# A change to a kernel

A Trainium2 kernel in raw Bass. Each change is traced through the code before it is run; then its result is given, and at the end why.

## The inputs

From the reference program:

~~~python
kernel_name = 'mk_prb_d1_jaxref_r4_b561d4'
_drawn_inputs = setup_inputs
def setup_inputs(seed: int=0):
    np.random.seed(seed)
    _w = jnp.asarray
    def _L0_attn_setup():
        import jax, jax.numpy as jnp
        import numpy as np
        D_MODEL = 512
        NUM_HEADS = 16
        DK = D_MODEL // NUM_HEADS
        key = jax.random.key(seed)
        kx, kq, kk, kv, ko = jax.random.split(key, 5)
        s = 1.0 / np.sqrt(D_MODEL)
        return {'x': jax.random.normal(kx, (4, 512, D_MODEL), dtype=jnp.float32), 'Wq': jax.random.normal(kq, (D_MODEL, D_MODEL), dtype=jnp.float32) * s, 'Wk': jax.random.normal(kk, (D_MODEL, D_MODEL), dtype=jnp.float32) * s, 'Wv': jax.random.normal(kv, (D_MODEL, D_MODEL), dtype=jnp.float32) * s, 'Wo': jax.random.normal(ko, (D_MODEL, D_MODEL), dtype=jnp.float32) * s}
    _L0_attn_in = _L0_attn_setup()
    def _L0_ffn_setup():
        import jax, jax.numpy as jnp
        import numpy as np
        B, S, H, I = (1, 64, 512, 1536)
        def _quantized_matmul(x, w, scale):
            wq = w.astype(jnp.float8_e4m3fn).astype(x.dtype)
            y = jnp.einsum('bsi,io->bso', x, wq)
            return y * scale
        key = jax.random.key(seed)
        ks = jax.random.split(key, 7)
        return {'x': jax.random.normal(ks[0], (B, S, H), dtype=jnp.float32), 'gate_w': jax.random.normal(ks[1], (H, I), dtype=jnp.float32) * 0.02, 'up_w': jax.random.normal(ks[2], (H, I), dtype=jnp.float32) * 0.02, 'down_w': jax.random.normal(ks[3], (I, H), dtype=jnp.float32) * 0.02, 'gate_scale': jax.random.uniform(ks[4], (I,), dtype=jnp.float32, minval=0.5, maxval=1.5), 'up_scale': jax.random.uniform(ks[5], (I,), dtype=jnp.float32, minval=0.5, maxval=1.5), 'down_scale': jax.random.uniform(ks[6], (H,), dtype=jnp.float32, minval=0.5, maxval=1.5)}
    _L0_ffn_in = _L0_ffn_setup()
    _d = {'L0_attn_x': _L0_attn_in['x'], 'L0_attn_Wq': _L0_attn_in['Wq'], 'L0_attn_Wk': _L0_attn_in['Wk'], 'L0_attn_Wv': _L0_attn_in['Wv'], 'L0_attn_Wo': _L0_attn_in['Wo'], 'L0_ffn_gate_w': _L0_ffn_in['gate_w'], 'L0_ffn_up_w': _L0_ffn_in['up_w'], 'L0_ffn_down_w': _L0_ffn_in['down_w'], 'L0_ffn_gate_scale': _L0_ffn_in['gate_scale'], 'L0_ffn_up_scale': _L0_ffn_in['up_scale'], 'L0_ffn_down_scale': _L0_ffn_in['down_scale']}
    _x0 = _d['L0_attn_x']
    _d['L0_attn_x'] = jax.random.normal(jax.random.fold_in(jax.random.key(seed), 1), (4, 1024, 512), dtype=_x0.dtype)
    del _x0
    return _d
def setup_inputs(seed=0):
    import zlib
    import numpy as np
    out = dict(_drawn_inputs(seed))
    spreads = {}
    factors = {}
    for name, (base, spread) in spreads.items():
        noise = np.random.default_rng([zlib.crc32(name.encode()), seed]).standard_normal(out[name].shape)
        drawn = base * np.exp(spread * noise) if base else spread * noise
        out[name] = jnp.asarray(drawn.astype(out[name].dtype))
    for name, factor in factors.items():
        out[name] = (out[name] * factor).astype(out[name].dtype)
    return out
~~~

## The kernel

This version passes the check below. Parts that the changes do not touch are left out, as marked.

~~~python
# ... lines 1 to 4 stand in the diff
F16 = mybir.dt.float16
I32 = mybir.dt.int32
U32 = mybir.dt.uint32
ALU = mybir.AluOpType
ACT = mybir.ActivationFunctionType
AX = mybir.AxisListType
RMAX = bass.bass_isa.ReduceOp.max
ds = bass.ds
P = 128
B, S, D = 4, 1024, 512
H, DK = 16, 32
INNER = 1536
KC = D // P
FC = INNER // P
NH = B * H
TILE = 512
NT = B * S // TILE
NB = TILE // P
QB = S // P
VE = 2 * DK + 2
VN = 2 * DK + 1
HI, LO = 0, 1
# ... lines 27 to 31 left out
MSCALE = 1024.0
MASKED = -3.0e38
HEADS_PER_IT = 4
NIT = NH // HEADS_PER_IT
LAG = S // (2 * P)
FT = 2 * P
# ... lines 38 to 43 stand in the diff
           [(0, 512, 512)], [(1, 512, 512)], [(2, 512, 512)], [(3, 512, 512)],
           [(4, 512, 512)], [(5, 640, 384), (7, 896, 128)]]
NM, NE = len(M_UNITS), len(E_UNITS)
# ... lines 47 to 50 left out
        at = u * 512
# ... lines 52 to 62 left out
M_STEP = {1: (0, 1), 2: (2,), 3: (3,), 4: (4,), 5: (5, 6), 6: (7, 8), 7: (9, 10), 8: (11,)}
# ... lines 64 to 67 left out
DOWN_PIECES = 6
# ... lines 69 to 84 left out
def wait(eng, sem, value):
    if isinstance(value, int) and value <= 0:
        return
    eng.wait_ge(sem, value)
def wait_apart(eng, sem, value, counted):
# ... lines 90 to 99 stand in the diff
    gate_v = gate_w.rearrange("(k p) (h f) -> k h p f", p=P, h=2)
    up_v = up_w.rearrange("(k p) (h f) -> k h p f", p=P, h=2)
    down_v = down_w.rearrange("(c p) (t o) -> t p c o", p=P, o=DCOL)
    with ExitStack() as ctx:
        def sb(name, shape, dt):
            return ctx.enter_context(nc.sbuf_tensor(name, shape, dt))
        def sem(name):
            return ctx.enter_context(nc.semaphore(name))
# ... lines 108 to 123 left out
        nt1 = sb("nt1", [P, NB], F32)
# ... lines 125 to 131 stand in the diff
        bound = sb("bound", [P, 4], F32)
        gs = sb("gs", [P, FC], F32)
        us = sb("us", [P, FC], F32)
# ... lines 135 to 140 left out
        ones_set = sem("ones_set")
# ... lines 142 to 160 left out
        qk_stored = [sem(f"qk_stored{i}") for i in range(4)]
        v_stored = sem("v_stored")
        xt_stored = sem("xt_stored")
        round_link = sem("round_link")
        rounded = sem("rounded")
        ffmax_done = sem("ffmax_done")
# ... lines 167 to 172 stand in the diff
        def over_tiles(eng, tile):
# ... lines 174 to 178 left out
            for i in range(2):
# ... lines 180 to 185 stand in the diff
                for i, src in enumerate((gate_v, up_v)):
                    sp.dma_start(raw[:, i:i + 1, :],
                                 src[ds(t // 2, 1), ds(t % 2, 1)].rearrange("k h p f -> p (k h) f")
                                 ).then_inc(ffw_loaded, 16)
                sp.dma_start(raw[:, 2, :].rearrange("p (c o) -> p c o", c=FC),
                             down_v[ds(t, 1)].rearrange("a p c o -> p (a c) o")).then_inc(ffw_loaded, 16)
# ... lines 192 to 199 left out
            gate_s, up_s, down_s = scales
            with nc.allow_non_contiguous_dma(reason="two vectors of 1536 scales"):
                sp.dma_start(gs[:, :], gate_s.rearrange("(c p) -> p c", p=P)).then_inc(small_loaded, 16)
                sp.dma_start(us[:, :], up_s.rearrange("(c p) -> p c", p=P)).then_inc(small_loaded, 16)
# ... lines 204 to 209 stand in the diff
                    sp.dma_start(xn_dram[ds(2 * t + half, 1)].rearrange("a p w k t -> p (a w k) t"),
# ... lines 211 to 216 stand in the diff
                    sp.dma_start(dst[ds(t // 2, 1), ds(t % 2, 1), c % 4].rearrange("b u p w t -> p (b u w) t"),
                                 qk_st[c % 4][:, :, :]).then_inc(qk_stored[c % 4], 16)
                    if c == (6 if isinstance(t, int) and t == 0 else 3) and not (isinstance(t, int) and t >= NT - 2):
                        load_x(t + 2)
                sp.wait_ge(lo_done, 12 * t + 12)
                vdst = v_dram.rearrange("(b h) p (u k) e -> b u p h (k e)", b=B, u=2)
# ... lines 223 to 229 stand in the diff
                sp.wait_ge(qk_stored[i], 16 * 2 * NT)
            sp.wait_ge(v_stored, 16 * NT)
            sp.wait_ge(xt_stored, 16 * 2 * NT)
        @block.gpsimd
        def _(pool):
            nc.gpsimd.memset(ident[:, :], 0.0).then_inc(ident_zero, 1)
            pool.wait_ge(ident_zero, 1)
# ... lines 237 to 242 stand in the diff
                nc.gpsimd.tensor_tensor(x_part[:, LO, :, :], xn[:, :, :], x_part[:, HI, :, :],
                                        ALU.subtract).then_inc(xlo_done, 1)
# ... lines 245 to 260 left out
        def _(act):
# ... lines 262 to 304 left out
        def _(dve):
# ... lines 306 to 356 left out
            def weights_low(m):
                dve.wait_ge(w_hi_done, m + 1)
                nc.vector.scalar_tensor_tensor(w_part[m % 2][:, LO, :, :].rearrange("p c k -> p (c k)"),
                                               w_raw[m][:, :, :].rearrange("p c k -> p (c k)"), w_inv[:, m:m + 1],
                                               w_part[m % 2][:, HI, :, :].rearrange("p c k -> p (c k)"),
                                               ALU.mult, ALU.subtract).then_inc(w_lo_done, 1)
            def copy_x(t, par):
                for n in (1, 3):
# ... lines 365 to 370 stand in the diff
            weights_low(0)
# ... lines 372 to 375 left out
            weights_power(1)
# ... lines 377 to 386 stand in the diff
                nc.vector.tensor_scalar(mag, mag, 2.0 ** -6, 2.0 ** 119, ALU.max, ALU.mult).then_inc(round_link, 1)
                dve.wait_ge(round_link, n + 2)
                nc.vector.scalar_tensor_tensor(part, mag, 1.5 * 2.0 ** -99, part, ALU.mult, ALU.add
                                               ).then_inc(round_link, 1)
# ... lines 391 to 400 stand in the diff
                dve.wait_ge(small_loaded, 48)
                nc.vector.tensor_reduce(ff4[:, 0:2], ff_max[:, :, :], AX.X, ALU.max)
                nc.vector.tensor_reduce(ff4[:, 2:3], gs[:, :], AX.X, ALU.max, apply_absolute_value=True)
                nc.vector.tensor_reduce(ff4[:, 3:4], us[:, :], AX.X, ALU.max,
                                        apply_absolute_value=True).then_inc(ffmax_done, 1)
                dve.wait_ge(ffg_done, 1)
                step(nc.vector.tensor_scalar(bound[:, 0:2], ff4g[:, 0:2], 2.0 ** -9, 1.125 * D, ALU.add, ALU.mult), 4)
                step(nc.vector.tensor_tensor(bound[:, 0:2], bound[:, 0:2], ff4g[:, 2:4], ALU.mult), 5)
                step(nc.vector.tensor_tensor(bound[:, 2:3], bound[:, 0:1], bound[:, 1:2], ALU.mult), 6)
                step(nc.vector.tensor_scalar(bound[:, 2:3], bound[:, 2:3], 2.0 ** -50, 2.0 ** 100, ALU.max, ALU.min), 7)
                step(nc.vector.tensor_scalar(bound[:, 2:3].bitcast(U32), bound[:, 2:3].bitcast(U32), EXP_BITS, None,
                                             ALU.bitwise_and), 8)
                step(nc.vector.reciprocal(bound[:, 3:4], bound[:, 2:3]), 9)
                step(nc.vector.tensor_scalar(bound[:, 3:4], bound[:, 3:4], 2.0 ** 13, None, ALU.mult), 10)
                step(nc.vector.tensor_scalar(bound[:, 2:3], bound[:, 2:3], 2.0 ** -14, None, ALU.mult), 11)
                nc.vector.tensor_scalar(half_gs[:, :], gs[:, :], 0.5, None, ALU.mult)
                nc.vector.scalar_tensor_tensor(c_ff[:, :], gs[:, :], bound[:, 3:4], us[:, :], ALU.mult, ALU.mult)
                step(nc.vector.tensor_scalar(ds_row[:, :], ds_row[:, :], bound[:, 2:3], None, ALU.mult), 12)
# ... lines 419 to 422 left out
            first_tile = {0: ("max 2",), 1: ("power 2",), 3: ("low 2",), 4: ("statistics",), 5: ("factor",),
                          6: ("normalise",), 7: ("round 0",), 8: ("round 1",), 9: ("round 2",)}
            second_tile = {0: ("statistics",), 1: ("factor",), 2: ("normalise", "max 3"), 3: ("power 3",),
# ... lines 426 to 434 stand in the diff
                    if peeled and t == c == 0:
                        weights_low(1)
                    dve.wait_ge(hi_done, 12 * t + c + 1)
                    src = bank[2 + c % 4][:, :]
                    if c < 8:
                        nc.vector.tensor_tensor(qk_st[c % 4][:, LO, :], src, qk_st[c % 4][:, HI, :],
                                                ALU.subtract).then_inc(lo_done, 1)
# ... lines 442 to 445 left out
                    for what in plan.get(c, ()):
                        name, _, m = what.partition(" ")
                        if name == "max":
                            weights_max(int(m))
                        elif name == "power":
                            weights_power(int(m))
                            if m == "3":
# ... lines 453 to 466 stand in the diff
            def fill(n, part, signal):
                dst = pair_of_pieces(n)
# ... lines 469 to 490 left out
            def tile(t, par):
                for c in range(12):
# ... lines 493 to 510 left out
                            first = False
# ... lines 512 to 521 stand in the diff
    out_v = out.rearrange("b (i p) d -> (b i) p d", p=P)
    with ExitStack() as ctx:
        def sb(name, shape, dt):
# ... lines 525 to 540 stand in the diff
        attn = sb("attn", [P, 2, QB, D], F32)
        a_part = sb("a_part", [P, 2, D], F16)
# ... lines 543 to 549 left out
        res = sb("res", [P, QB, D], F32)
        o_sb = [sb(f"o_sb{i}", [P, D], F32) for i in range(2)]
# ... lines 552 to 571 stand in the diff
        p_hi = sem("p_hi")
# ... lines 573 to 592 left out
        dve_waits = sem("dve_waits")
        pool_waits = sem("pool_waits")
        block = ctx.enter_context(nc.Block())
        def over_iterations(eng, step):
            step(0, False)
            with eng.Fori(1, LAG) as it:
# ... lines 599 to 612 stand in the diff
            s, u = k // NE, k % NE
            at = slice(u * 512, (u + 1) * 512)
            eng.wait_ge(p_hi, STEPS * it + k + 1)
            ops.tensor_tensor(probs[s % 2][:, LO, at], p32[k % RING][:, :], probs[s % 2][:, HI, at],
                              ALU.subtract).then_inc(signal, 1)
# ... lines 618 to 624 left out
        def _(sp):
# ... lines 626 to 655 stand in the diff
            def store_out(b, i, r):
                sp.wait_ge(o_ready, 2 * r + i + 1)
                sp.dma_start(out_v[ds(b, 1)].rearrange("a p d -> p (a d)"), o_sb[i][:, :]).then_inc(out_stored[i], 16)
# ... lines 659 to 662 left out
            for i in range(2):
                sp.wait_ge(out_stored[i], 16 * (NIT + 1))
                sp.wait_ge(row_loaded[i], 16 * (NIT + (i == 0)))
            for i in range(4):
                sp.wait_ge(q_loaded[i], 96 * (NIT + (i < 3)))
                sp.wait_ge(v_loaded[i], 16 * (NIT + (i < 2)))
# ... lines 669 to 679 stand in the diff
                pool.wait_ge(xb_loaded, 16 * (t + 1))
                nc.gpsimd.tensor_tensor(at, ff_out[:, :], at, ALU.add).then_inc(res_done, 1)
            def low_of_attention(i, r, part, rows):
                pool.wait_ge(split_link, 2 * r + i + 1)
                nc.gpsimd.tensor_tensor(part[:, LO, :], rows, part[:, HI, :], ALU.subtract).then_inc(split_done, 1)
# ... lines 685 to 688 left out
            def iteration(it, with_out):
                for s in range(HEADS_PER_IT):
                    for u in range(NE):
                        if u in DIAGONAL:
# ... lines 693 to 697 left out
                            nc.gpsimd.affine_select(out=at, in_=at, compare_op=ALU.is_ge, fill=0.0, base=0,
                                                    pattern=[[0, blocks], [1, P]], channel_multiplier=-1
# ... lines 700 to 720 left out
        def _(act):
# ... lines 722 to 776 left out
            act.wait_ge(o_done, 2 * NH)
            with act.Fori(NIT - LAG, NIT) as r:
                for i in range(2):
                    act.wait_ge(turn_mm, 2 * r + i - 1)
# ... lines 781 to 818 stand in the diff
                nc.vector.tensor_copy(o_low[:, :, :], o_half[:, :, 0:DK])
                nc.vector.reciprocal(rsum[:, :], o_half[:, :, 2 * DK]).then_inc(o_link, 1)
                dve.wait_ge(o_link, 4 * n + 2 * half + 1)
                nc.vector.tensor_tensor(o_sum[:, :, :], o_half[:, :, DK:2 * DK], o_low[:, :, :],
                                        ALU.add).then_inc(o_link, 1)
                dve.wait_ge(o_link, 4 * n + 2 * half + 2)
                blocks = slice(half * QB // 2, (half + 1) * QB // 2)
                dst = attn[:, ds(batch % 2, 1), blocks, ds(head * DK, DK)].rearrange("p a i d -> p (a i) d")
# ... lines 827 to 834 left out
            def add_output(i, r, src=misc):
                dve.wait_ge(op_mm, 2 * r + i + 1)
                dve.wait_ge(out_stored[i], 16 * (r + 1))
                blk = (r % 4) * 2 + i
# ... lines 839 to 845 left out
            def swiglu(f, t):
                g = FC * t + f
                dve.wait_ge(tanh_done, g + 1)
                wait(dve, fu_done, g)
                nc.vector.scalar_tensor_tensor(ga[:, :], th[f % 2][:, :], 1.0, ff_bank[f % 2][:, 0:FT],
                                               ALU.add, ALU.mult).then_inc(ga_done, 1)
                dve.wait_ge(ga_done, g + 1)
# ... lines 853 to 881 stand in the diff
                            add_output(ADD_OUT_STEP[k], it - LAG)
                        if k in ADD_DOWN_STEP and not isinstance(it, int):
# ... lines 884 to 903 left out
                last_iteration(r, True)
# ... lines 905 to 921 stand in the diff
                at = 0
# ... lines 923 to 965 left out
            def turn_attention(i, r, out=misc, src=a_part):
                pe.wait_ge(split_done, 2 * r + i + 1)
                dst = out[:, :].bitcast(F16).rearrange("p (w k t) -> p w k t", w=2, k=KC)
# ... lines 969 to 973 left out
            def project(i, piece, r, out=misc, src=a_t):
# ... lines 975 to 977 left out
                for m, (ap, wp, kc) in list(enumerate(products))[piece * 4:piece * 4 + 4]:
                    mm = nc.tensor.matmul(out[:, :], src[:, ap, kc, :], wo_t[:, wp, kc, :],
                                          start=(m == 0), stop=(m == len(products) - 1))
# ... lines 981 to 991 stand in the diff
                for s in range(HEADS_PER_IT):
                    n = 4 * it + s
                    for u in range(NE):
                        k = s * NE + u
                        if u == 0:
                            pe.wait_ge(row_loaded[s], 16 * (it + 1))
# ... lines 998 to 1004 stand in the diff
                            for i in PV_STEP.get(u, ()):
                                values(n - 1, (s + 3) % 4, i)
                        if k in ROW_STEP:
                            if s in (0, 1) and not first:
                                pe.wait_ge(dn_link, 2 * it - 1 + s)
                            elif s in (2, 3) and with_out:
# ... lines 1011 to 1017 stand in the diff
                                    pe.wait_ge(mt_copied, 4 * it + 1 + i)
# ... lines 1019 to 1045 left out
            def last_iteration(r, more):
                last_turn(1, r)
                last_project(0, r)
# ... lines 1049 to 1055 stand in the diff
            last_iteration(NIT - 1, False)
def build(nc, x, wq, wk, wv, wo, gate_w, up_w, down_w, gate_s, up_s, down_s, out):
    q_dram = nc.dram_tensor("q_parts", (2, NH, DK, S), F16, kind="Internal").ap()
    k_dram = nc.dram_tensor("k_parts", (2, NH, DK, S), F16, kind="Internal").ap()
    v_dram = nc.dram_tensor("v_parts", (NH, P, QB, VE), F16, kind="Internal").ap()
    xn_dram = nc.dram_tensor("xn_parts", (NIT, P, 2, KC, FT), F16, kind="Internal").ap()
# ... lines 1062 to 1076 stand in the diff
    import numpy as _np
    import concourse.bacc as _bacc
# ... lines 1079 to 1082 left out
    for name in _INS:
        a = _np.ascontiguousarray(inputs[name])
        arrays[f"in_{name}"] = a
        args.append(nc.dram_tensor(f"in_{name}", a.shape, _mybir.dt.from_np(a.dtype), kind="ExternalInput").ap())
    args.append(nc.dram_tensor("out_0", (B, S, D), F32, kind="ExternalOutput").ap())
# ... lines 1088 to 1090 left out
~~~

## The check

Each version is built for the chip and then run in the instruction-level simulator with its race detector on. The run must end, and the outputs must be finite and agree with the reference within bounds. A version can fail by a data race, a semaphore race, a deadlock, NaN or inf, wrong values, a read of memory that it has not written, or a refusal by the build. The simulator fills memory that was never written with NaN and refuses most reads of bytes that still belong to an earlier tile.

## Change 1, to the kernel above

~~~diff
--- before.py
+++ after.py
@@ -1,4 +1,5 @@
 from contextlib import ExitStack
+from types import SimpleNamespace
 import concourse.bass as bass
 from concourse import mybir
 F32 = mybir.dt.float32
@@ -38,6 +39,9 @@
 WEIGHTS_SPLIT = {(0, 2): (2,), (1, 3): (3,)}
 WEIGHTS_COPIED = {(0, 3): (1,), (0, 5): (2,), (1, 8): (3,)}
 X_TURNED = 10
+HEADS_LOADED = {(NT - 2, 0): 0, (NT - 2, 6): 1, (NT - 1, 2): 2}
+EARLY_MAXIMA = ({c: (2 * (c - 2), 2 * (c - 2) + 1) for c in range(2, 8)},
+                {c: (2 * (c - 5), 2 * (c - 5) + 1) for c in range(5, 11)})
 M_UNITS = ([(i, 0, (i + 1) * P, i) for i in range(4)]
            + [u for i in range(4, 8) for u in ((i, 0, 512, i), (i, 512, (i + 1) * P - 512, i + 4))])
 E_UNITS = [[(0, 0, 512)], [(1, 128, 384), (3, 384, 128)], [(2, 256, 256), (6, 768, 256)],
@@ -90,10 +94,63 @@
     eng.wait_ge(sem, value)
     if not isinstance(value, int):
         eng.sem_inc(counted, 1)
-def prepare(nc, x, weights, ffn, scales, q_dram, k_dram, v_dram, xn_dram, keep, bank):
+def load_head(sp, rows, n, i):
+    for dst, dram, parts in ((rows.q_st[i], rows.q_dram, (HI, LO, HI)), (rows.k_st[i], rows.k_dram, (HI, HI, LO))):
+        for r, w in enumerate(parts):
+            sp.dma_start(dst[r * DK:(r + 1) * DK, :], dram[w, ds(n, 1)].rearrange("a d t -> (a d) t")
+                         ).then_inc(rows.q_loaded[i], 16)
+def load_v(sp, rows, n, i):
+    sp.dma_start(rows.v_sb[i][:, :, :], rows.v_dram[ds(n, 1)].rearrange("a p k e -> p (a k) e")
+                 ).then_inc(rows.v_loaded[i], 16)
+def store_row(sp, rows, i, m):
+    sp.wait_ge(rows.mt_copied, m)
+    sp.dma_start(rows.q_st[i][3 * DK:3 * DK + 2, :], rows.m_row[i % 2][:, :]).then_inc(rows.row_loaded[i], 16)
+def maxima_scores(nc, pe, rows, banks, m, i, units):
+    part = slice(0, 3 * DK)
+    for u in units:
+        blk, k0, w, _ = M_UNITS[u]
+        wait(pe, rows.m_red, NM * m + u + 1 - len(banks))
+        nc.tensor.matmul(banks[u % len(banks)][:, 0:w], rows.q_st[i][part, blk * P:(blk + 1) * P],
+                         rows.k_st[i][part, k0:k0 + w], start=True, stop=True).then_inc(rows.m_mm, 1)
+def row_maxima(nc, dve, rows, banks, m, units, counted):
+    for u in units:
+        i, k0, w, col = M_UNITS[u]
+        if u == 0 and not (isinstance(m, int) and m == 0):
+            wait_apart(dve, rows.m_link, 3 * m, counted)
+        if len(banks) > 2:
+            wait(dve, rows.m_red, NM * m + u - 1)
+        src = banks[u % len(banks)][:, 0:w]
+        if k0 + w == (i + 1) * P:
+            wait_apart(dve, rows.m_mm, NM * m + u + 1, counted)
+            ins = nc.vector.tensor_tensor_reduce(
+                out=rows.junk[u % 2][:, 0:w], in0=src, in1=rows.mask[:, 512 - w:512], scale=1.0, scalar=MASKED,
+                op0=ALU.add, op1=ALU.max, accum_out=rows.mx[:, col:col + 1])
+        else:
+            dve.wait_ge(rows.m_mm, NM * m + u + 1)
+            ins = nc.vector.tensor_reduce(rows.mx[:, col:col + 1], src, AX.X, ALU.max)
+        ins.then_inc(rows.m_red, 1)
+def split_maxima(nc, dve, rows, m):
+    mx, m_part = rows.mx, rows.m_part
+    dve.wait_ge(rows.m_red, NM * (m + 1))
+    nc.vector.tensor_tensor(mx[:, 4:8], mx[:, 4:8], mx[:, 8:12], ALU.max).then_inc(rows.m_link, 1)
+    dve.wait_ge(rows.m_link, 3 * m + 1)
+    wait(dve, rows.mt_mm, m)
+    nc.vector.tensor_scalar(m_part[:, 0:8], mx[:, 0:8], -1.0 / MSCALE, None, ALU.mult).then_inc(rows.m_link, 1)
+    dve.wait_ge(rows.m_link, 3 * m + 2)
+    nc.vector.scalar_tensor_tensor(m_part[:, 8:16], mx[:, 0:8], -1.0 / MSCALE, m_part[:, 0:8],
+                                   ALU.mult, ALU.subtract).then_inc(rows.m_link, 1)
+def turn_maxima(nc, pe, rows, misc, ident, m):
+    pe.wait_ge(rows.m_link, 3 * (m + 1))
+    nc.tensor.transpose(misc[0:16, 0:P // 2].bitcast(F16), rows.m_part[:, :], ident[:, :]).then_inc(rows.mt_mm, 1)
+def copy_row(nc, dve, rows, misc, m, i, last_use):
+    dve.wait_ge(rows.mt_mm, m + 1)
+    wait(dve, rows.row_loaded[(i + 2) % 4], 16 * last_use)
+    nc.vector.tensor_copy(rows.m_row[i % 2][:, :], misc[0:16, 0:P // 2].bitcast(F16)).then_inc(rows.mt_copied, 1)
+def prepare(nc, x, weights, ffn, scales, xn_dram, keep, rows, bank):
     wo_t, wg8, wu8, wd8, ident, s_exp, c_out, half_gs, c_ff, ds_row = (
         keep[n] for n in ("wo_t", "wg8", "wu8", "wd8", "ident", "s_exp", "c_out", "half_gs", "c_ff", "ds_row"))
     gate_w, up_w, down_w = ffn
+    q_dram, k_dram, v_dram = rows.q_dram, rows.k_dram, rows.v_dram
     x_v = x.rearrange("b (u k p) d -> (b u) p k d", k=NB, p=P)
     GC = INNER // 2
     DCOL = D // NT
@@ -125,7 +182,7 @@
         qk_st = [sb(f"qk_st{i}", [P, 2, TILE], F16) for i in range(4)]
         v_st = sb("v_st", [P, H, NB, VE], F16)
         raw = sb("raw", [P, 3, GC], F32)
-        cmag = sb("cmag", [P, 3, GC], F32)
+        cmag = sb("cmag", [P, GC], F32)
         ff_max = sb("ff_max", [P, 2, NT], F32)
         ff4 = sb("ff4", [P, 4], F32)
         ff4g = sb("ff4g", [P, 4], F32)
@@ -167,6 +224,9 @@
         ffg_done = sem("ffg_done")
         fin_link = sem("fin_link")
         waits_apart = sem("waits_apart")
+        mask_zero = sem("mask_zero")
+        mask_set = sem("mask_set")
+        k_ones_set = sem("k_ones_set")
         block = ctx.enter_context(nc.Block())
         LINKS = 4 + 4 * NEWTON
         ROUND_LINKS = 3
@@ -180,6 +240,7 @@
                 tile(NT - 2 + i, i)
         def has_next(t):
             return not (isinstance(t, int) and t == NT - 1)
+        early_banks = (bank[0], bank[1], bank[6], bank[7])
         @block.sync
         def _(sp):
             def load_ffn_weights(t):
@@ -204,6 +265,8 @@
             sp.dma_start(ds_row[:, :], down_s.rearrange("(a d) -> a d", a=1).broadcast_to([P, D])).then_inc(
                 small_loaded, 16)
             def tile(t, par):
+                if isinstance(t, int) and t == NT - 1:
+                    store_row(sp, rows, 0, 1)
                 sp.wait_ge(xt_act, 2 * t + 2)
                 sp.wait_ge(xt_dve, 2 * t + 2)
                 for half in range(2):
@@ -211,6 +274,14 @@
                                  x_t[par][:, :, :, half * FT:(half + 1) * FT].rearrange("p w k t -> p (w k) t")
                                  ).then_inc(xt_stored, 16)
                 for c in range(8):
+                    if isinstance(t, int) and (t, c) in HEADS_LOADED:
+                        n = HEADS_LOADED[t, c]
+                        for i in range(4):
+                            sp.wait_ge(qk_stored[i], 16 * 2 * (S // TILE))
+                        load_head(sp, rows, n, n)
+                        if n < 2:
+                            sp.wait_ge(v_stored, 16 * (S // TILE))
+                            load_v(sp, rows, n, n)
                     dst = (q_dram if c < 4 else k_dram).rearrange(
                         "w (b c a) d (u t) -> b u c (a d) w t", b=B, c=KC, u=2)
                     sp.wait_ge(lo_done, 12 * t + c + 1)
@@ -223,7 +294,7 @@
                 sp.dma_start(vdst[ds(t // 2, 1), ds(t % 2, 1)].rearrange("b u p h e -> p (b u h) e"),
                              v_st[:, :, :, :].rearrange("p h k e -> p h (k e)")).then_inc(v_stored, 16)
                 if has_next(t):
-                    sp.wait_ge(rounded, t + 1)
+                    sp.wait_ge(rounded, 3 * (t + 1))
                     load_ffn_weights(t + 1)
             over_tiles(sp, tile)
             for i in range(4):
@@ -237,6 +308,11 @@
             nc.gpsimd.affine_select(out=ident[:, :], in_=ident[:, :], compare_op=ALU.not_equal, fill=1.0, base=0,
                                     pattern=[[-1, P]], channel_multiplier=1).then_inc(ident_set, 1)
             nc.gpsimd.memset(v_st[:, :, :, 2 * DK:VE], 1.0).then_inc(ones_set, 1)
+            nc.gpsimd.memset(rows.mask[:, :], 0.0).then_inc(mask_zero, 1)
+            pool.wait_ge(mask_zero, 1)
+            nc.gpsimd.affine_select(out=rows.mask[:, 512 - P:512], in_=rows.mask[:, 512 - P:512],
+                                    compare_op=ALU.is_ge, fill=MASKED, base=0, pattern=[[-1, P]],
+                                    channel_multiplier=1).then_inc(mask_set, 1)
             def x_low(t):
                 pool.wait_ge(xhi_done, t + 1)
                 wait(pool, xt_mm, 4 * t)
@@ -365,6 +441,8 @@
                     dve.wait_ge(xt_mm, 4 * t + n + 1)
                     wait(dve, xt_stored, 32 * (t - 1))
                     nc.vector.tensor_copy(x_t[par][:, n // 2, 2:4, :], pair_of_pieces(n)).then_inc(xt_dve, 1)
+            for k_rows in rows.k_st:
+                nc.vector.memset(k_rows[3 * DK:3 * DK + 2, :], MSCALE).then_inc(k_ones_set, 1)
             weights_max(0)
             weights_power(0)
             norm_statistics(0)
@@ -377,10 +455,11 @@
             copy_x(0, 0)
             def round_weights(t, i):
                 n = 3 * ROUND_LINKS * t + ROUND_LINKS * i
-                part, mag = raw[:, i:i + 1, :], cmag[:, i:i + 1, :]
+                part, mag = raw[:, i:i + 1, :], cmag[:, :].unsqueeze(1)
                 dve.wait_ge(ffw_loaded, 48 * (t + 1))
                 if i < 2:
                     nc.vector.tensor_reduce(ff_max[:, i, ds(t, 1)], part, AX.XY, ALU.max, apply_absolute_value=True)
+                wait(dve, rounded, 3 * t + i)
                 nc.vector.tensor_scalar(mag.bitcast(U32), part.bitcast(U32), EXP_BITS, None, ALU.bitwise_and
                                         ).then_inc(round_link, 1)
                 dve.wait_ge(round_link, n + 1)
@@ -391,10 +470,11 @@
                 dve.wait_ge(round_link, n + 3)
                 if i < 2:
                     dst = (wg8, wu8)[i][:, :, :].rearrange("p k (h f) -> p (k h) f", h=2)[:, ds(t, 1), :]
-                    nc.vector.scalar_tensor_tensor(dst, mag, -1.5 * 2.0 ** -99, part, ALU.mult, ALU.add)
+                    nc.vector.scalar_tensor_tensor(dst, mag, -1.5 * 2.0 ** -99, part, ALU.mult, ALU.add
+                                                   ).then_inc(rounded, 1)
                 else:
                     nc.vector.scalar_tensor_tensor(
-                        wd8[:, :, ds(t * DCOL, DCOL)], cmag[:, 2, :].rearrange("p (c o) -> p c o", c=FC),
+                        wd8[:, :, ds(t * DCOL, DCOL)], cmag[:, :].rearrange("p (c o) -> p c o", c=FC),
                         -1.5 * 2.0 ** -99, raw[:, 2, :].rearrange("p (c o) -> p c o", c=FC),
                         ALU.mult, ALU.add).then_inc(rounded, 1)
             def feed_forward_factors():
@@ -426,9 +506,12 @@
                            4: ("low 3",), 5: ("round 0",), 7: ("round 1",), 8: ("round 2",)}
             other_tile = {0: ("statistics",), 1: ("factor",), 2: ("normalise",), 4: ("round 0",),
                           6: ("round 1",), 8: ("round 2",)}
+            before_last = {0: ("statistics",), 1: ("factor",), 2: ("normalise",), 4: ("round 0",),
+                           6: ("round 1",), 9: ("round 2",)}
+            last_tile = {1: ("round 0",), 2: ("round 1",), 3: ("round 2",), 4: ("feed-forward factors",)}
             def tile(t, par):
                 peeled = isinstance(t, int)
-                plan = first_tile if peeled and t == 0 else second_tile if peeled and t == 1 else other_tile
+                plan = {0: first_tile, 1: second_tile, NT - 2: before_last, NT - 1: last_tile}[t] if peeled else other_tile
                 for c in range(12):
                     for m in WEIGHTS_COPIED.get((t, c), ()) if peeled else ():
                         copy_weights(m)
@@ -453,14 +536,23 @@
                                 factors_of_weights()
                         elif name == "low":
                             weights_low(int(m))
+                        elif name == "feed-forward":
+                            feed_forward_factors()
                         elif name == "round":
                             round_weights(t, int(m))
                         elif has_next(t):
                             {"statistics": norm_statistics, "factor": norm_factor, "normalise": normalise}[name](t + 1)
                     if c == X_TURNED and has_next(t):
                         copy_x(t + 1, 1 - par)
-                    if peeled and t == NT - 1 and c == 9:
-                        feed_forward_factors()
+                    if peeled and t >= NT - 2:
+                        head = t - (NT - 2)
+                        if head == 0 and c == min(EARLY_MAXIMA[0]):
+                            dve.wait_ge(mask_set, 1)
+                        row_maxima(nc, dve, rows, early_banks, head, EARLY_MAXIMA[head].get(c, ()), waits_apart)
+                        if head == 0 and c == max(EARLY_MAXIMA[0]):
+                            split_maxima(nc, dve, rows, 0)
+                        if head == 0 and c == max(EARLY_MAXIMA[0]) + 1:
+                            copy_row(nc, dve, rows, bank[7], 0, 0, 0)
             over_tiles(dve, tile)
         @block.tensor
         def _(pe):
@@ -512,10 +604,21 @@
                     mm.then_inc(proj_mm, 1)
                     for m in WEIGHTS_COPIED.get((t, c + 1), ()) if isinstance(t, int) else ():
                         turn_weights(m, t + 1)
+                    if isinstance(t, int) and t >= NT - 2:
+                        head = t - (NT - 2)
+                        if c == min(EARLY_MAXIMA[head]):
+                            pe.wait_ge(rows.q_loaded[head], 96)
+                            wait(pe, rows.mt_copied, head)
+                        maxima_scores(nc, pe, rows, early_banks, head, head, EARLY_MAXIMA[head].get(c, ()))
+                        if head == 0 and c == max(EARLY_MAXIMA[0]) + 1:
+                            turn_maxima(nc, pe, rows, bank[7], ident, 0)
+                    if isinstance(t, int) and t == NT - 2 and c == X_TURNED - 1:
+                        pe.wait_ge(rows.m_red, NM)
+                        pe.wait_ge(rows.mt_copied, 1)
                     if c == X_TURNED - 1 and has_next(t):
                         turn_x(t + 1, 3 if isinstance(t, int) and t == 0 else 4)
             over_tiles(pe, tile)
-def attend(nc, x, out, q_dram, k_dram, v_dram, xn_dram, keep, bank):
+def attend(nc, x, out, xn_dram, keep, rows, bank):
     wo_t, wg8, wu8, wd8, ident, s_exp, c_out, half_gs, c_ff, ds_row = (
         keep[n] for n in ("wo_t", "wg8", "wu8", "wd8", "ident", "s_exp", "c_out", "half_gs", "c_ff", "ds_row"))
     x_v = x.rearrange("b (i p) d -> (b i) p d", p=P)
@@ -525,16 +628,13 @@
             return ctx.enter_context(nc.sbuf_tensor(name, shape, dt))
         def sem(name):
             return ctx.enter_context(nc.semaphore(name))
-        q_st = [sb(f"q_st{i}", [3 * DK + 2, S], F16) for i in range(4)]
-        k_st = [sb(f"k_st{i}", [3 * DK + 2, S], F16) for i in range(4)]
-        v_sb = [sb(f"v_sb{i}", [P, QB, VE], F16) for i in range(4)]
+        rows.q_st.append(sb("q_st3", [3 * DK + 2, S], F16))
+        rows.k_st.append(sb("k_st3", [3 * DK + 2, S], F16))
+        for i in (2, 3):
+            rows.v_sb.append(sb(f"v_sb{i}", [P, QB, VE], F16))
+        q_st, k_st, v_sb = rows.q_st, rows.k_st, rows.v_sb
         p32 = [sb(f"p32_{i}", [P, 512], F32) for i in range(RING)]
         probs = [sb(f"probs{i}", [P, 2, NE * 512], F16) for i in range(2)]
-        mask = sb("mask", [P, 512], F32)
-        junk = [sb(f"junk{i}", [P, 512], mybir.dt.bfloat16) for i in range(2)]
-        mx = sb("mx", [P, 12], F32)
-        m_part = sb("m_part", [P, 16], F16)
-        m_row = [sb(f"m_row{i}", [16, P], F16) for i in range(2)]
         rsum = sb("rsum", [P, QB // 2], F32)
         o_low = sb("o_low", [P, QB // 2, DK], F32)
         o_sum = sb("o_sum", [P, QB // 2, DK], F32)
@@ -552,20 +652,11 @@
         st_bank, m_bank = bank[0:2], bank[2:4]
         o_bank, ff_bank, misc = bank[4], bank[5:7], bank[7]
         o_half = o_bank[:, 0:QB // 2 * VN].rearrange("p (i e) -> p i e", e=VN)
-        q_loaded = [sem(f"q_loaded{i}") for i in range(4)]
-        v_loaded = [sem(f"v_loaded{i}") for i in range(4)]
-        row_loaded = [sem(f"row_loaded{i}") for i in range(4)]
+        q_loaded, v_loaded, row_loaded, mt_copied = rows.q_loaded, rows.v_loaded, rows.row_loaded, rows.mt_copied
         xt_loaded = sem("xt_loaded")
         xb_loaded = sem("xb_loaded")
         out_stored = [sem(f"out_stored{i}") for i in range(2)]
         ones_set = sem("ones_set2")
-        mask_zero = sem("mask_zero")
-        mask_set = sem("mask_set")
-        m_mm = sem("m_mm")
-        m_red = sem("m_red")
-        m_link = sem("m_link")
-        mt_mm = sem("mt_mm")
-        mt_copied = sem("mt_copied")
         e_mm = sem("e_mm")
         exp_done = sem("exp_done")
         diag_done = sem("diag_done")
@@ -599,14 +690,6 @@
                 step(it, False)
             with eng.Fori(LAG, NIT) as it:
                 step(it, True)
-        def load_head(sp, n, i):
-            for dst, dram, rows in ((q_st[i], q_dram, (HI, LO, HI)), (k_st[i], k_dram, (HI, HI, LO))):
-                for r, w in enumerate(rows):
-                    sp.dma_start(dst[r * DK:(r + 1) * DK, :], dram[w, ds(n, 1)].rearrange("a d t -> (a d) t")
-                                 ).then_inc(q_loaded[i], 16)
-        def load_v(sp, n, i):
-            sp.dma_start(v_sb[i][:, :, :], v_dram[ds(n, 1)].rearrange("a p k e -> p (a k) e")
-                         ).then_inc(v_loaded[i], 16)
         def take_low(eng, ops, units, it, k, signal):
             if k % NE not in units or (isinstance(it, int) and it == 0 and k < 0):
                 return
@@ -626,30 +709,22 @@
             def load_tile(t):
                 sp.dma_start(xt[:, :, :, :].rearrange("p w k t -> p (w k) t"),
                              xn_dram[ds(t, 1)].rearrange("a p w k t -> p (a w k) t")).then_inc(xt_loaded, 16)
-            def store_row(i, m):
-                sp.wait_ge(mt_copied, m)
-                sp.dma_start(q_st[i][3 * DK:3 * DK + 2, :], m_row[i % 2][:, :]).then_inc(row_loaded[i], 16)
             for i in range(2):
                 sp.sem_inc(out_stored[i], 16)
-            for n in range(3):
-                load_head(sp, n, n)
-                if n < 2:
-                    load_v(sp, n, n)
             load_tile(0)
-            store_row(0, 1)
             def iteration(it, with_out):
                 for s in range(HEADS_PER_IT):
                     n = 4 * it + s
                     wait(sp, e_mm, NE * n)
-                    load_head(sp, (n + 3) % NH, (s + 3) % 4)
+                    load_head(sp, rows, (n + 3) % NH, (s + 3) % 4)
                     wait(sp, pv_mm, 2 * (n - 1))
-                    load_v(sp, (n + 2) % NH, (s + 2) % 4)
+                    load_v(sp, rows, (n + 2) % NH, (s + 2) % 4)
                     if with_out and s in (2, 3):
                         store_out(2 * (it - LAG) + s - 2, s - 2, it - LAG)
                     if s == 3:
                         sp.dma_start(res[:, ds(it % 4 * 2, 2), :],
                                      x_v[ds(2 * it, 2)].rearrange("a p d -> p a d")).then_inc(xb_loaded, 16)
-                    store_row((s + 1) % 4, n + 2)
+                    store_row(sp, rows, (s + 1) % 4, n + 2)
                     if s == 3:
                         sp.wait_ge(ff_mm, FC * (it + 1))
                         load_tile((it + 1) % NIT)
@@ -669,11 +744,6 @@
             sp.wait_ge(xt_loaded, 16 * (NIT + 1))
         @block.gpsimd
         def _(pool):
-            nc.gpsimd.memset(mask[:, :], 0.0).then_inc(mask_zero, 1)
-            pool.wait_ge(mask_zero, 1)
-            nc.gpsimd.affine_select(out=mask[:, 512 - P:512], in_=mask[:, 512 - P:512], compare_op=ALU.is_ge,
-                                    fill=MASKED, base=0, pattern=[[-1, P]], channel_multiplier=1
-                                    ).then_inc(mask_set, 1)
             def add_down(i, t):
                 at = res[:, ds(t % 4 * 2 + i, 1), :].rearrange("p a d -> p (a d)")
                 pool.wait_ge(dn_link, 2 * t + i + 1)
@@ -781,38 +851,6 @@
                     nc.scalar.copy(late_part[i][:, HI, :], attention_rows(i, r)).then_inc(split_link, 1)
         @block.vector
         def _(dve):
-            def row_maxima(m, units):
-                for u in units:
-                    i, k0, w, col = M_UNITS[u]
-                    if u == 0 and not (isinstance(m, int) and m == 0):
-                        wait_apart(dve, m_link, 3 * m, dve_waits)
-                    if k0 + w == (i + 1) * P:
-                        wait_apart(dve, m_mm, NM * m + u + 1, dve_waits)
-                    else:
-                        dve.wait_ge(m_mm, NM * m + u + 1)
-                    src = m_bank[u % 2][:, 0:w]
-                    if k0 + w == (i + 1) * P:
-                        ins = nc.vector.tensor_tensor_reduce(
-                            out=junk[u % 2][:, 0:w], in0=src, in1=mask[:, 512 - w:512], scale=1.0, scalar=MASKED,
-                            op0=ALU.add, op1=ALU.max, accum_out=mx[:, col:col + 1])
-                    else:
-                        ins = nc.vector.tensor_reduce(mx[:, col:col + 1], src, AX.X, ALU.max)
-                    ins.then_inc(m_red, 1)
-            def split_maxima(m):
-                dve.wait_ge(m_red, NM * (m + 1))
-                nc.vector.tensor_tensor(mx[:, 4:8], mx[:, 4:8], mx[:, 8:12], ALU.max).then_inc(m_link, 1)
-                dve.wait_ge(m_link, 3 * m + 1)
-                wait(dve, mt_mm, m)
-                nc.vector.tensor_scalar(m_part[:, 0:8], mx[:, 0:8], -1.0 / MSCALE, None, ALU.mult
-                                        ).then_inc(m_link, 1)
-                dve.wait_ge(m_link, 3 * m + 2)
-                nc.vector.scalar_tensor_tensor(m_part[:, 8:16], mx[:, 0:8], -1.0 / MSCALE, m_part[:, 0:8],
-                                               ALU.mult, ALU.subtract).then_inc(m_link, 1)
-            def copy_row(m, i, last_use):
-                dve.wait_ge(mt_mm, m + 1)
-                wait(dve, row_loaded[(i + 2) % 4], 16 * last_use)
-                nc.vector.tensor_copy(m_row[i % 2][:, :], misc[0:16, 0:P // 2].bitcast(F16)
-                                      ).then_inc(mt_copied, 1)
             def normalise(n, half):
                 batch, head = n // H, n % H
                 dve.wait_ge(pv_mm, 2 * n + half + 1)
@@ -853,29 +891,22 @@
                 wait(dve, fuse_lo, g - FU + 1)
                 nc.vector.scalar_tensor_tensor(fu[f % FU][:, :], ff_bank[f % 2][:, FT:2 * FT], c_ff[:, f:f + 1],
                                                ga[:, :], ALU.mult, ALU.mult).then_inc(fu_done, 1)
-            for i in range(4):
-                last = nc.vector.memset(k_st[i][3 * DK:3 * DK + 2, :], MSCALE)
-            last.then_inc(ones_set, 1)
-            dve.wait_ge(mask_set, 1)
-            row_maxima(0, range(NM))
-            split_maxima(0)
-            copy_row(0, 0, 0)
-            row_maxima(1, range(NM))
+            nc.vector.memset(k_st[3][3 * DK:3 * DK + 2, :], MSCALE).then_inc(ones_set, 1)
             def iteration(it, with_out):
                 for s in range(HEADS_PER_IT):
                     n = 4 * it + s
                     for u in range(NE):
                         k = s * NE + u
                         if u == 0:
-                            split_maxima(n + 1)
+                            split_maxima(nc, dve, rows, n + 1)
                         if u == 4 and not (isinstance(it, int) and n == 0):
                             normalise(n - 1, 0)
                         for f, t in at_step(SWIGLU_STEP, it, k):
                             swiglu(f, t)
-                        row_maxima(n + 2, M_STEP.get(u, ()))
+                        row_maxima(nc, dve, rows, m_bank, n + 2, M_STEP.get(u, ()), dve_waits)
                         take_low(dve, nc.vector, DVE_LOW, it, k - 2, p_lo_dve)
                         if k in ROW_STEP:
-                            copy_row(n + 1, (s + 1) % 4, it if s == 0 else it + 1)
+                            copy_row(nc, dve, rows, misc, n + 1, (s + 1) % 4, it if s == 0 else it + 1)
                         if u == NE - 1 and not (isinstance(it, int) and n == 0):
                             normalise(n - 1, 1)
                         if with_out and k in ADD_OUT_STEP:
@@ -905,17 +936,6 @@
             last_iteration(NIT - 1, False)
         @block.tensor
         def _(pe):
-            def maxima_scores(m, i, units):
-                rows = slice(0, 3 * DK)
-                for u in units:
-                    blk, k0, w, _ = M_UNITS[u]
-                    wait(pe, m_red, NM * m + u - 1)
-                    nc.tensor.matmul(m_bank[u % 2][:, 0:w], q_st[i][rows, blk * P:(blk + 1) * P],
-                                     k_st[i][rows, k0:k0 + w], start=True, stop=True).then_inc(m_mm, 1)
-            def turn_maxima(m):
-                pe.wait_ge(m_link, 3 * (m + 1))
-                nc.tensor.transpose(misc[0:16, 0:P // 2].bitcast(F16), m_part[:, :], ident[:, :]
-                                    ).then_inc(mt_mm, 1)
             def scores(n, s, u):
                 e = NE * n + u
                 wait(pe, exp_done, e - 1)
@@ -981,11 +1001,6 @@
                 if piece == PROJ_PIECES - 1:
                     mm.then_inc(op_mm, 1)
             pe.wait_ge(ones_set, 1)
-            pe.wait_ge(q_loaded[0], 96)
-            maxima_scores(0, 0, range(NM))
-            turn_maxima(0)
-            pe.wait_ge(q_loaded[1], 96)
-            maxima_scores(1, 1, range(NM))
             def iteration(it, with_out):
                 first = isinstance(it, int)
                 r = it - LAG
@@ -998,7 +1013,7 @@
                         scores(n, s, u)
                         if u == 1:
                             pe.wait_ge(q_loaded[(s + 2) % 4], 96 * ((it + 1) if s < 2 else (it + 2)))
-                        maxima_scores(n + 2, (s + 2) % 4, M_STEP.get(u, ()))
+                        maxima_scores(nc, pe, rows, m_bank, n + 2, (s + 2) % 4, M_STEP.get(u, ()))
                         if not (first and n == 0):
                             if u in (1, 5):
                                 start_values(n - 1, (s + 3) % 4, it if s == 0 else it + 1, 3 if u == 1 else NE)
@@ -1011,7 +1026,7 @@
                                 pe.wait_ge(o_ready, 2 * r + s - 1)
                             else:
                                 pe.wait_ge(mt_copied, n + 1)
-                            turn_maxima(n + 1)
+                            turn_maxima(nc, pe, rows, misc, ident, n + 1)
                         if not first:
                             for i, piece in DOWN_STEP.get(k, ()):
                                 if piece == 0:
@@ -1049,7 +1064,7 @@
                 if more:
                     last_turn(0, r + 1)
                 last_project(1, r)
-            pe.wait_ge(m_red, NM * (NH + 2))
+            pe.wait_ge(rows.m_red, NM * (NH + 2))
             last_turn(0, NIT - LAG)
             with pe.Fori(NIT - LAG, NIT - 1) as r:
                 last_iteration(r, True)
@@ -1062,15 +1077,28 @@
     with ExitStack() as ctx:
         def sb(name, shape, dt):
             return ctx.enter_context(nc.sbuf_tensor(name, shape, dt))
+        def sem(name):
+            return ctx.enter_context(nc.semaphore(name))
         bank = [ctx.enter_context(nc.psum_tensor(f"bank{i}", [P, 512], F32)) for i in range(8)]
         keep = {"wo_t": sb("wo_t", [P, 2, KC, D], F16), "wg8": sb("wg8", [P, KC, INNER], F16),
                 "wu8": sb("wu8", [P, KC, INNER], F16), "wd8": sb("wd8", [P, FC, D], F16),
                 "ident": sb("ident", [P, P], F16), "s_exp": sb("s_exp", [P, 1], F32),
                 "c_out": sb("c_out", [P, 1], F32), "half_gs": sb("half_gs", [P, FC], F32),
                 "c_ff": sb("c_ff", [P, FC], F32), "ds_row": sb("ds_row", [P, D], F32)}
-        prepare(nc, x, (wq, wk, wv, wo), (gate_w, up_w, down_w), (gate_s, up_s, down_s),
-                q_dram, k_dram, v_dram, xn_dram, keep, bank)
-        attend(nc, x, out, q_dram, k_dram, v_dram, xn_dram, keep, bank)
+        rows = SimpleNamespace(
+            q_dram=q_dram, k_dram=k_dram, v_dram=v_dram,
+            q_st=[sb(f"q_st{i}", [3 * DK + 2, S], F16) for i in range(3)],
+            k_st=[sb(f"k_st{i}", [3 * DK + 2, S], F16) for i in range(3)],
+            v_sb=[sb(f"v_sb{i}", [P, QB, VE], F16) for i in range(2)],
+            mask=sb("mask", [P, 512], F32), junk=[sb(f"junk{i}", [P, 512], mybir.dt.bfloat16) for i in range(2)],
+            mx=sb("mx", [P, 12], F32), m_part=sb("m_part", [P, 16], F16),
+            m_row=[sb(f"m_row{i}", [16, P], F16) for i in range(2)],
+            q_loaded=[sem(f"q_loaded{i}") for i in range(4)], v_loaded=[sem(f"v_loaded{i}") for i in range(4)],
+            row_loaded=[sem(f"row_loaded{i}") for i in range(4)],
+            m_mm=sem("m_mm"), m_red=sem("m_red"), m_link=sem("m_link"), mt_mm=sem("mt_mm"),
+            mt_copied=sem("mt_copied"))
+        prepare(nc, x, (wq, wk, wv, wo), (gate_w, up_w, down_w), (gate_s, up_s, down_s), xn_dram, keep, rows, bank)
+        attend(nc, x, out, xn_dram, keep, rows, bank)
 _INS = ["L0_attn_x", "L0_attn_Wq", "L0_attn_Wk", "L0_attn_Wv", "L0_attn_Wo", "L0_ffn_gate_w", "L0_ffn_up_w",
         "L0_ffn_down_w", "L0_ffn_gate_scale", "L0_ffn_up_scale", "L0_ffn_down_scale"]
 def kernel(**inputs):
~~~

### Trace

1. Hunks in order.
- Constants: `HEADS_LOADED`, `EARLY_MAXIMA`.
- Module helpers: `load_head`, `load_v`, `store_row`, `maxima_scores`, `row_maxima`, `split_maxima`, `turn_maxima`, `copy_row`, over a `rows` namespace.
- `prepare`: `cmag` goes from [P, 3, GC] to [P, GC]; three semaphores are added; `early_banks` is banks 0, 1, 6, 7.
- Sync engine: `store_row(0, 1)` at tile 7, head loads at (6,0), (6,6), (7,2), and a `rounded` wait of 3*(t+1).
- Pool builds the mask. DVE fills rows 96:98 of three `k_st`.
- `round_weights` uses one `cmag` and increments `rounded` three times per tile.
- New plans for tiles 6 and 7; early row maxima on DVE and PE.
- `attend`: the same prologue is removed, with only `q_st3`, `k_st3`, `v_sb2`, `v_sb3` allocated there.
- `build`: shared buffers and 17 semaphores.

2. Constants. NT = 4*1024/512 = 8 and NM = 4+8 = 12. `EARLY_MAXIMA[0]` covers c=2..7 with units (0,1) to (10,11). `EARLY_MAXIMA[1]` covers c=5..10 with the same units. All 12 units occur once for each head. The plan lookup `{0:..., 1:..., NT - 2:..., NT - 1:...}[t]` needs peeled t in {0,1,6,7}. The visible `tile(NT - 2 + i, i)` gives 6 and 7; the lines for the first peels are left out.

3. Head loads from DRAM. Does head 0 exist in DRAM at tile 6? Batch 0 is tiles 0 and 1. Each `qk_stored[i]` gets two stores of 16 per tile, so 64 after tile 1. The load waits for `16 * 2 * (S // TILE)` = 64 on all four. The v wait is 16*2 = 32, which is tiles 0 and 1. The Trainium skill warns that two DMAs in flight on one semaphore can fill each other's count. Here tile 6, c=0 is far past 64: a `qk_st` slot has to be rewritten before its next store, and SP sees `lo_done` of the rewritten data. The waits protecting that rewrite are in omitted lines. Stores of tile 6 go to batch 3, other addresses. No fault is visible.

4. Load counts. `load_head` issues six DMAs of 16, so `q_loaded[n]` reaches 96. PE waits `rows.q_loaded[head], 96` at c=2 of tile 6 and c=5 of tile 7. SP issues head 0 before its c=0 `lo_done` wait, and head 1 before its c=6 wait in tile 6. Neither depends on the PE instruction that waits. Head 2 is issued in tile 7 and first awaited by `pe.wait_ge(q_loaded[(s + 2) % 4], 96 * ...)` in `attend`. The final counts 96*(NIT+(i<3)), 16*(NIT+(i<2)) and 16*(NIT+(i==0)) keep their values, because the same loads and one row store merely moved.

5. Banks, head 0. Projections use `bank[2 + c % 4]`, banks 2 to 5; the scores use 0, 1, 6, 7. The turned x goes through `pair_of_pieces`, whose banks are omitted. If they are these four, tile 6's copies must have finished before its projections can use `x_t`, thus before c=2. PE waits `m_red >= u-3`: u=4 waits 1, so unit 0 is reduced; u=11 waits 8, so unit 7 is reduced. Each bank is free before its overwrite.

6. Turning the maxima. Unit 11 is in bank 7, and so is the transpose. `turn_maxima` at c=8 waits `m_link >= 3`, whose first step waits `m_red >= 12`. Bank 7 is read out by then. Then `pe.wait_ge(rows.m_red, NM)` and `pe.wait_ge(rows.mt_copied, 1)` stand ahead of `turn_x(7)` at c=9. DVE's `copy_row` is at c=8 and needs only PE's c=8 work. There is no cycle and no bank overlap.

7. Head 1 in tile 7. PE at c=5 has projected with `x_t` of tile 7, so the turned pieces are copied out. Unit 0 waits `m_red >= 9`, already met. Unit 4 at c=7 waits 13 and unit 5 waits 14; DVE supplies these at c=5, after the c=5 projection only. Unit 11 at c=10 waits 20, which is head 1's unit 7 from c=8. No cycle.

8. With four banks, can `junk[u % 2]` be written twice without order? `wait(dve, rows.m_red, NM * m + u - 1)` means unit u-2 is complete: u=2 waits 1 and u=11 waits 10. In `attend`, unit 0 of head 2 waits through PE for m_red 23, so unit 10 of head 1 (count 23) is complete. `mx` for head 1 waits `m_link >= 3`; head 2 waits 6, produced by `split_maxima(1)` at u=0 in `attend`. Closed.

9. Mask and constants. Pool writes the mask and signals `mask_set`; DVE waits `mask_set` at c=2 of tile 6, before unit 0. `k_ones_set` is never waited. PE in `prepare` reads `part = slice(0, 3 * DK)`, rows 0:96, while the memset covers 96:98 and the DMAs write 0:96. Rows 96:98 are first read in `attend`, in a later Block, like `half_gs`, which also crosses that boundary with no semaphore of its own. The DVE queue has run its full program with many awaited later completions, such as `lo_done` of the last tile. `k_st[3]` is still guarded by `ones_set`.

10. Row store. `store_row(sp, rows, 0, 1)` at tile 7 waits `mt_copied >= 1`, set in tile 6 at c=8. SP's preceding wait is `rounded >= 21`, met by round 2 at c=9 of tile 6. It moves 16*128 = 2048 elements into 2*1024. `row_loaded[0]` becomes 16, what `pe.wait_ge(row_loaded[s], 16 * (it + 1))` expects. `attend` next stores row 1 with m=2. Consistent.

11. One `cmag`. For t=0: i=0 waits nothing, i=1 waits 1, i=2 waits 2. For t=3: 9, 10, 11. For t=7: 21, 22, 23. Each is the completion of the last read of `cmag`. The internal links n+1..n+3 are unchanged. SP reloads `raw` after 3*(t+1), when all three are finished. Shapes agree: `cmag[:, :].unsqueeze(1)` is [P,1,768], as is `raw[:, i:i+1, :]`. The down case rearranges 768 as 12*64.

12. Tile 7 plan. Round 0 at c=1 waits `ffw_loaded` 384. SP issues that load after `lo_done` 84 and `rounded` 21, both from tile 6. The feed-forward factors at c=4 follow round 2 at c=3; `"feed-forward factors".partition(" ")` gives `feed-forward`, which is matched. They wait `ffg_done` from Pool. Pool's last visible tile work is x_low of tile 7, triggered in tile 6; its surrounding lines are omitted. All `ff_max` columns are written before round 1's awaited links finish. No cycle is visible.

13. Entry to `attend`. Its first maxima are n+2 = 2 on two banks, waiting 12*2+0-1 = 23; head 1's 12 units give 24. `split_maxima(1)` waits m_red 24 and mt_mm 1, both reached. `wait_apart` with integer m adds no count in `prepare`; in `attend` it still uses `dve_waits` with the same number of calls inside the loops.

14. Space. Shared in bytes: 6144+6144 for q and k, 2112 for v, 2048 mask, 2048 junk, 48+32+512 = 19088. `cmag` gives back 6144, so `prepare` grows by 12944. Most of its allocations are omitted, so the total cannot be formed. `attend` holds the same set as earlier. Semaphores in `prepare` grow by 20, and many of its others are omitted too.

15. Weighing. No visible fault. The riskiest new access is the score matmuls into banks 0, 1, 6 and 7 around the x transposes; `pe.wait_ge(rows.m_red, NM)` with `pe.wait_ge(rows.mt_copied, 1)` closes it. The remaining risk is the SBUF total of `prepare`, which the printed lines do not settle. The forecast is a pass.

Verdict before the run: it passes the check (chance of passing: 80 in 100).

### Result

The version passed the check.

## Why change 1 passed

A near version failed with a data race:

~~~text
RaceCondition: Serialization hazard (Pool instruction with Q7 core 6 writing SBUF partitions 96-111 then Pool instruction with Q7 core 0 writing SBUF partitions 96-111): the earlier instruction is Pool instruction #10 and engine Pool is only synchronized with Pool instructions through #9 when the current instruction issues; two Q7 cores both reading, or both writing, the same 16 SBUF partitions at the same time can corrupt data and hang the Pool engine (seen on trn2 hardware). Make the Pool engine wait for the earlier instruction's completion before it issues the current one.
Earlier instruction:
[cut]
~~~

From that version to this one (the hunks that bear on the fault; 4 others are left out):

~~~diff
--- before.py
+++ after.py
@@ -312,6 +314,4 @@
                                     compare_op=ALU.is_ge, fill=MASKED, base=0, pattern=[[-1, P]],
                                     channel_multiplier=1).then_inc(mask_set, 1)
-            for i in range(3):
-                nc.gpsimd.memset(rows.k_st[i][3 * DK:3 * DK + 2, :], MSCALE).then_inc(k_ones_set, 1)
             def x_low(t):
                 pool.wait_ge(xhi_done, t + 1)
@@ -442,4 +442,6 @@
                     wait(dve, xt_stored, 32 * (t - 1))
                     nc.vector.tensor_copy(x_t[par][:, n // 2, 2:4, :], pair_of_pieces(n)).then_inc(xt_dve, 1)
+            for k_rows in rows.k_st:
+                nc.vector.memset(k_rows[3 * DK:3 * DK + 2, :], MSCALE).then_inc(k_ones_set, 1)
             weights_max(0)
             weights_power(0)
~~~

The easiest place to break was the fill of rows 96:98 of the shared `k_st`. The near version did it on Pool, `nc.gpsimd.memset(rows.k_st[i][3 * DK:3 * DK + 2, :], MSCALE)`, directly after `affine_select` on `rows.mask`, with no wait between.

The rule comes from the message, with the settled core count: cores are counted from the operand's start partition. The mask instruction starts at 0, so core 6 writes partitions 96-111. The memset starts at 96, so core 0 writes there. The message's pair is core 6 then core 0, and its #10 is likely the mask `affine_select`; the mask memset before it is already awaited by `pool.wait_ge(mask_zero, 1)`. Different byte addresses do not help, since the hazard concerns the same 16 partitions.

The passing version has `nc.vector.memset(k_rows[3 * DK:3 * DK + 2, :], MSCALE)` on DVE, which has no Q7 cores. The kernel before the change also filled these rows on `nc.vector`.

The 4 hunks left out are not printed here, so they are not judged. The passing version also orders reuse of `junk` (`wait(dve, rows.m_red, NM * m + u - 1)`), reuse of the single `cmag` (`wait(dve, rounded, 3 * t + i)`) and the reload of `raw` after `3 * (t + 1)`. The near version's run stopped at the Pool hazard, so it shows nothing about those waits.

The trace in hindsight. The outcome was reached without its main risk: step 9 puts the mask on Pool and asks only who waits for the `k_st` fill, never which Q7 cores share partitions. Steps 8 and 11 did the useful work, closing the `junk` reuse (waits 1 to 10 for head 0) and the `cmag` reuse (21, 22, 23 at tile 7).

Recounted: 17 shared semaphores, 19088 bytes shared, 12944 net, `m_red` waits 9, 13, 14 and 20 for head 1.

Steps 3, 5 and 12 leaned on left-out lines; step 9 leaned on an unprinted ordering between the two Blocks. The pass settles, for the check, the space doubt of step 14, the bank doubt of step 5, the Pool doubt of step 12 and the unwaited `k_ones_set`. It settles nothing about the chip.

To carry over. When a small fill at a nonzero start partition is put on Pool beside a full-height Pool instruction, count the Q7 cores from each operand's start and require a wait between the two wherever different cores meet on the same 16 partitions.
